# A change to a kernel

A Trainium2 kernel in raw Bass. Each change is traced through the code before it is run; then its result is given, and at the end why.

## The inputs

The reference program's inputs, by name, type and shape:

~~~text
dense_ctx: float32 [1024, 16]
ids: int32 [1024, 32]
tbl_0: float32 [1000, 64]
tbl_1: float32 [125000, 64]
tbl_2: float32 [1000, 64]
tbl_3: float32 [1250, 64]
tbl_4: float32 [1000, 64]
tbl_5: float32 [125000, 64]
tbl_6: float32 [1250, 64]
tbl_7: float32 [1000, 64]
tbl_8: float32 [1250, 64]
tbl_9: float32 [1000, 64]
tbl_10: float32 [12500, 64]
tbl_11: float32 [1000, 64]
tbl_12: float32 [12500, 64]
tbl_13: float32 [1250, 64]
tbl_14: float32 [1250, 64]
tbl_15: float32 [1250, 64]
tbl_16: float32 [12500, 64]
tbl_17: float32 [125000, 64]
tbl_18: float32 [1000, 64]
tbl_19: float32 [1250, 64]
tbl_20: float32 [1000, 64]
tbl_21: float32 [12500, 64]
tbl_22: float32 [1000, 64]
tbl_23: float32 [1000, 64]
tbl_24: float32 [12500, 64]
tbl_25: float32 [1000, 64]
tbl_26: float32 [12500, 64]
tbl_27: float32 [1000, 64]
tbl_28: float32 [1250, 64]
tbl_29: float32 [12500, 64]
tbl_30: float32 [1000, 64]
tbl_31: float32 [1000, 64]
W_top1: float32 [512, 512]
b_top1: float32 [512]
W_top2: float32 [512, 256]
b_top2: float32 [256]
W_top3: float32 [256, 1]
L0_rec_kernel: float32 [64, 496, 64]
~~~

## The kernel

This version passes the check below.

~~~python
import concourse.bass as bass
from concourse import mybir
from contextlib import ExitStack
BATCH, FIELDS, EMBED, CTX = 1024, 32, 64, 16
H1, H2 = 512, 256
P = 128
BT = BATCH // P
HALVES = 2
HB = BATCH // HALVES
FIRST = [0] * (FIELDS + 1)
for _c in range(1, FIELDS):
    FIRST[_c + 1] = FIRST[_c] + (_c + 1) // 2
TILES = FIRST[FIELDS]
BANK_TILES = P // 2
BANKS = TILES // BANK_TILES
GROUP = 4
FIELD_OF = [c for c in range(1, FIELDS) for _ in range((c + 1) // 2)]
SPARE = [c for c in range(1, FIELDS, 2)]
CHUNK = 8
CHUNKS = TILES // CHUNK
K_SLOTS, RAW_SLOTS = 4, 2
ROW_SLOTS = 3
MOV_SLOTS = 2
PSUM_SLOTS = 2
PROD_SLOTS = 8
PAIR_AHEAD, SPLIT_AHEAD = 7, 5
GATHER_BOUND = 12
def pair_at(c):
    if c <= GATHER_BOUND:
        return FIRST[c] - 1
    return max(FIRST[c] - PAIR_AHEAD, FIRST[c - 1] + 1) - 1
def split_at(c):
    if c <= GATHER_BOUND:
        return FIRST[c] - 1
    return max(FIRST[c] - SPLIT_AHEAD, FIRST[c - 1] + 1) - 1
def lo_at(c):
    return min(split_at(c) + 1, FIRST[c] - 1)
def chunk_at(k):
    return -1 if k < K_SLOTS else CHUNK * (k - K_SLOTS + 1) + 1
def pairs_until(c):
    return c // 2 + 1
def build(nc, ids, tables, kmat, ctx_t, w1, b1, w2, b2, w3, out):
    f32, f32r, i32 = mybir.dt.float32, mybir.dt.float32r, mybir.dt.int32
    ALU, ACT = mybir.AluOpType, mybir.ActivationFunctionType
    ctx = ExitStack()
    with ctx:
        def sb(name, shape, dt=f32):
            return ctx.enter_context(nc.sbuf_tensor(name, shape, dt))
        def sem(name):
            return ctx.enter_context(nc.semaphore(name))
        idx = sb("idx", [P, BT * FIELDS], i32)
        rows = sb("rows", [P, ROW_SLOTS, BT, 2, EMBED])
        twice = sb("twice", [P, MOV_SLOTS, BT, 2, EMBED])
        k_raw = sb("k_raw", [P, RAW_SLOTS, CHUNK * P])
        k_split = sb("k_split", [P, K_SLOTS, CHUNK * P], f32r)
        mov_hi = sb("mov_hi", [P, MOV_SLOTS, BATCH], f32r)
        mov_lo = sb("mov_lo", [P, MOV_SLOTS, BATCH], f32r)
        pairs = sb("pairs", [P, FIELDS // 2, BATCH])
        prod = sb("prod", [P, PROD_SLOTS, BATCH])
        z = sb("z", [P, BANKS, BATCH])
        ctx_rows = sb("ctx_rows", [P, BANKS, BATCH])
        ident = sb("ident", [P, P])
        pick = sb("pick", [P, 62])
        w1_sb = sb("w1_sb", [P, BANKS, H1])
        w2_sb = sb("w2_sb", [P, H1 // P, H2])
        w3_sb = sb("w3_sb", [P, H2 // P])
        b1_sb = sb("b1_sb", [P, H1 // P])
        b2_sb = sb("b2_sb", [P, H2 // P])
        y_sb = sb("y_sb", [1, BATCH])
        h1 = prod[:, 0:4, :]
        h2 = prod[:, 4:6, :]
        psum = ctx.enter_context(nc.psum_tensor("psum", [P, 8, HB], f32))
        tile_ps = [psum[:, 2 * s:2 * s + 2, :] for s in range(PSUM_SLOTS)]
        turn_ps = psum[:, 4:6, :].rearrange("p h b -> p (h b)")
        z_ps = psum[:, 6:8, :]
        idx_loaded = sem("idx_loaded")
        rows_loaded = [sem(f"rows_loaded{s}") for s in range(2 * ROW_SLOTS)]
        raw_loaded = [sem(f"raw_loaded{s}") for s in range(RAW_SLOTS)]
        weights_loaded = sem("weights_loaded")
        ctx_zeroed = sem("ctx_zeroed")
        ctx_loaded = sem("ctx_loaded")
        ident_blank = sem("ident_blank")
        pick_blank = sem("pick_blank")
        consts_set = sem("consts_set")
        k_hi_done = sem("k_hi_done")
        k_lo_done = sem("k_lo_done")
        doubled = sem("doubled")
        pair_turned = sem("pair_turned")
        field_turned = sem("field_turned")
        pair_done = sem("pair_done")
        mov_hi_done = sem("mov_hi_done")
        mov_lo_done = sem("mov_lo_done")
        tile_done = sem("tile_done")
        prod_done = sem("prod_done")
        summed = sem("summed")
        z_done = sem("z_done")
        h1_ps_done = sem("h1_ps_done")
        h1_done = sem("h1_done")
        h2_ps_done = sem("h2_ps_done")
        h2_done = sem("h2_done")
        y_ps_done = sem("y_ps_done")
        y_done = sem("y_done")
        stored = sem("stored")
        block = ctx.enter_context(nc.Block())
        @block.sync
        def _(sp):
            sp.dma_start(idx[:, :], ids).then_inc(idx_loaded, 16)
            for k in range(CHUNKS):
                if k >= RAW_SLOTS:
                    sp.wait_ge(k_lo_done, k - RAW_SLOTS + 1)
                for half in range(2):
                    sp.dma_start(k_raw[64 * half:64 * half + 64, k % RAW_SLOTS, :],
                                 kmat[:, k * CHUNK * P:(k + 1) * CHUNK * P]).then_inc(raw_loaded[k % RAW_SLOTS], 16)
                if k == 3:
                    for dst, src in ((w1_sb[:, :, :], w1.rearrange("(k p) f -> p k f", p=P)),
                                     (w2_sb[:, :, :], w2.rearrange("(k p) f -> p k f", p=P)),
                                     (w3_sb[:, :], w3), (b1_sb[:, :], b1), (b2_sb[:, :], b2)):
                        sp.dma_start(dst, src).then_inc(weights_loaded, 16)
                    sp.wait_ge(ctx_zeroed, 1)
                    for n, c in enumerate(SPARE):
                        tile = FIRST[c + 1] - 1
                        row = 32 * (tile % GROUP) + 2 * (tile % BANK_TILES // GROUP) + 1
                        sp.dma_start(ctx_rows[row:row + 1, tile // BANK_TILES, :],
                                     ctx_t[n:n + 1, :]).then_inc(ctx_loaded, 16)
            sp.wait_ge(y_done, HALVES)
            sp.dma_start(out.rearrange("b one -> one b"), y_sb[:, :]).then_inc(stored, 16)
            sp.wait_ge(stored, 16)
        @block.gpsimd
        def _(pool):
            nc.gpsimd.memset(ident[:, :], 0.0).then_inc(ident_blank, 1)
            pool.wait_ge(ident_blank, 1)
            nc.gpsimd.affine_select(out=ident[:, :], in_=ident[:, :], compare_op=ALU.not_equal, fill=1.0, base=0,
                                    pattern=[[-1, P]], channel_multiplier=1).then_inc(consts_set, 1)
            pool.wait_ge(idx_loaded, 16)
            for f in range(FIELDS):
                if f >= 2 * ROW_SLOTS:
                    before = f - 2 * ROW_SLOTS
                    pool.wait_ge(pair_turned, pairs_until(before))
                    if before:
                        pool.wait_ge(doubled, before)
                for t in range(BT):
                    nc.gpsimd.indirect_dma_start(
                        out=rows[:, f // 2 % ROW_SLOTS, t, f % 2, :], out_offset=None, in_=tables[f],
                        in_offset=bass.IndirectOffsetOnAxis(ap=idx[:, f * BT + t:f * BT + t + 1], axis=0),
                    ).then_inc(rows_loaded[f % (2 * ROW_SLOTS)], 16)
        @block.tensor
        def _(pe):
            def transpose_pair(c):
                for f in (c - 1, c):
                    pe.wait_ge(rows_loaded[f % (2 * ROW_SLOTS)], 16 * BT * (f // (2 * ROW_SLOTS) + 1))
                if c > 1:
                    pe.wait_ge(mov_lo_done, c - 1)
                for t in range(BT):
                    two_fields = rows[:, c // 2 % ROW_SLOTS, t, :, :].rearrange("p f j -> p (f j)")
                    last = nc.tensor.transpose(turn_ps[:, t * P:(t + 1) * P], two_fields, ident[:, :])
                last.then_inc(pair_turned, 1)
            def transpose_field(c):
                pe.wait_ge(doubled, c)
                if c % 2:
                    pe.wait_ge(pair_done, pairs_until(c))
                else:
                    pe.wait_ge(mov_lo_done, c - 1)
                for t in range(BT):
                    same_field = twice[:, c % MOV_SLOTS, t, :, :].rearrange("p f j -> p (f j)")
                    last = nc.tensor.transpose(turn_ps[:, t * P:(t + 1) * P], same_field, ident[:, :])
                last.then_inc(field_turned, 1)
            def prepare(after):
                for c in range(1, FIELDS):
                    if c % 2 and pair_at(c) == after:
                        transpose_pair(c)
                    if split_at(c) == after:
                        transpose_field(c)
            def sum_group(group, half):
                bank_first = group % (BANK_TILES // GROUP) == 0
                if bank_first:
                    pe.wait_ge(z_done, HALVES * (group // (BANK_TILES // GROUP)))
                t = group % (BANK_TILES // GROUP)
                pe.wait_ge(prod_done, GROUP * (group + 1))
                for g in range(GROUP):
                    last = nc.tensor.matmul(z_ps[32 * g:32 * g + 32, half, :], pick[:, 30 - 2 * t:62 - 2 * t],
                                            prod[:, (GROUP * group + g) % PROD_SLOTS, half * HB:(half + 1) * HB],
                                            start=bank_first, stop=t == BANK_TILES // GROUP - 1)
                last.then_inc(summed, 1)
            pe.wait_ge(consts_set, 3)
            prepare(-1)
            for n in range(TILES):
                c = FIELD_OF[n]
                if n == FIRST[c]:
                    pe.wait_ge(mov_lo_done, c)
                if n % CHUNK == 0:
                    pe.wait_ge(k_lo_done, n // CHUNK + 1)
                if n >= PSUM_SLOTS:
                    pe.wait_ge(prod_done, n - PSUM_SLOTS + 1)
                k_tile = k_split[:, n // CHUNK % K_SLOTS, n % CHUNK * P:(n % CHUNK + 1) * P]
                for half in range(HALVES):
                    b = slice(half * HB, (half + 1) * HB)
                    nc.tensor.matmul(tile_ps[n % PSUM_SLOTS][:, half, :], k_tile, mov_hi[:, c % MOV_SLOTS, b],
                                     start=True, stop=False)
                    last = nc.tensor.matmul(tile_ps[n % PSUM_SLOTS][:, half, :], k_tile, mov_lo[:, c % MOV_SLOTS, b],
                                            start=False, stop=True)
                last.then_inc(tile_done, 1)
                if n % GROUP in (1, 3) and n >= GROUP:
                    sum_group(n // GROUP - 1, n % GROUP // 2)
                prepare(n)
            for half in range(HALVES):
                sum_group(TILES // GROUP - 1, half)
            pe.wait_ge(weights_loaded, 5 * 16)
            pe.wait_ge(z_done, HALVES * BANKS)
            pe.wait_ge(prod_done, TILES)
            for half in range(HALVES):
                b = slice(half * HB, (half + 1) * HB)
                for m in range(H1 // P):
                    for k in range(BANKS):
                        last = nc.tensor.matmul(psum[:, 4 * half + m, :], w1_sb[:, k, m * P:(m + 1) * P], z[:, k, b],
                                                start=k == 0, stop=k == BANKS - 1)
                    last.then_inc(h1_ps_done, 1)
            for half in range(HALVES):
                b = slice(half * HB, (half + 1) * HB)
                pe.wait_ge(h1_done, H1 // P * (half + 1))
                for m in range(H2 // P):
                    for k in range(H1 // P):
                        last = nc.tensor.matmul(psum[:, 4 * half + m, :], w2_sb[:, k, m * P:(m + 1) * P], h1[:, k, b],
                                                start=k == 0, stop=k == H1 // P - 1)
                    last.then_inc(h2_ps_done, 1)
            for half in range(HALVES):
                b = slice(half * HB, (half + 1) * HB)
                pe.wait_ge(h2_done, H2 // P * (half + 1))
                for k in range(H2 // P):
                    last = nc.tensor.matmul(psum[0:1, 4 * half + 2, :], w3_sb[:, k:k + 1], h2[:, k, b],
                                            start=k == 0, stop=k == H2 // P - 1)
                last.then_inc(y_ps_done, 1)
        @block.scalar
        def _(act):
            def round_chunk(k):
                act.wait_ge(raw_loaded[k % RAW_SLOTS], 32 * (k // RAW_SLOTS + 1))
                if k >= K_SLOTS:
                    act.wait_ge(tile_done, CHUNK * (k - K_SLOTS + 1))
                nc.scalar.copy(k_split[:, k % K_SLOTS, :], k_raw[:, k % RAW_SLOTS, :]).then_inc(k_hi_done, 1)
            def double_field(c):
                act.wait_ge(rows_loaded[c % (2 * ROW_SLOTS)], 16 * BT * (c // (2 * ROW_SLOTS) + 1))
                if c > MOV_SLOTS:
                    act.wait_ge(field_turned, c - MOV_SLOTS)
                field = rows[:, c // 2 % ROW_SLOTS, :, c % 2, :]
                nc.scalar.copy(twice[:, c % MOV_SLOTS, :, :, :],
                               field.unsqueeze(2).broadcast_to([P, BT, 2, EMBED])).then_inc(doubled, 1)
            def keep_pair(c):
                act.wait_ge(pair_turned, pairs_until(c))
                nc.scalar.copy(pairs[:, c // 2, :], turn_ps).then_inc(pair_done, 1)
            def round_field(c):
                act.wait_ge(field_turned, c)
                if c > MOV_SLOTS:
                    act.wait_ge(tile_done, FIRST[c - MOV_SLOTS + 1])
                nc.scalar.copy(mov_hi[:, c % MOV_SLOTS, :], turn_ps).then_inc(mov_hi_done, 1)
            for n in range(-1, TILES):
                for k in range(CHUNKS):
                    if chunk_at(k) - 2 == n or (n == -1 and chunk_at(k) == -1):
                        round_chunk(k)
                for c in range(1, FIELDS):
                    if pair_at(c) == n:
                        double_field(c)
                    if c % 2 and pair_at(c) == n:
                        keep_pair(c)
                    if split_at(c) == n:
                        round_field(c)
            for half in range(HALVES):
                b = slice(half * HB, (half + 1) * HB)
                for m in range(H1 // P):
                    act.wait_ge(h1_ps_done, H1 // P * half + m + 1)
                    nc.scalar.activation(h1[:, m, b], psum[:, 4 * half + m, :], ACT.Relu,
                                         bias=b1_sb[:, m:m + 1]).then_inc(h1_done, 1)
            for half in range(HALVES):
                b = slice(half * HB, (half + 1) * HB)
                for m in range(H2 // P):
                    act.wait_ge(h2_ps_done, H2 // P * half + m + 1)
                    nc.scalar.activation(h2[:, m, b], psum[:, 4 * half + m, :], ACT.Relu,
                                         bias=b2_sb[:, m:m + 1]).then_inc(h2_done, 1)
            for half in range(HALVES):
                act.wait_ge(y_ps_done, half + 1)
                nc.scalar.copy(y_sb[:, half * HB:(half + 1) * HB], psum[0:1, 4 * half + 2, :]).then_inc(y_done, 1)
        @block.vector
        def _(dve):
            def finish_chunk(k):
                dve.wait_ge(k_hi_done, k + 1)
                lo = k_split[64:128, k % K_SLOTS, :]
                nc.vector.tensor_tensor(lo, k_raw[64:128, k % RAW_SLOTS, :], lo.bitcast(f32),
                                        ALU.subtract).then_inc(k_lo_done, 1)
            def finish_field(c):
                dve.wait_ge(mov_hi_done, c)
                nc.vector.tensor_tensor(mov_lo[:, c % MOV_SLOTS, :], turn_ps, mov_hi[:, c % MOV_SLOTS, :].bitcast(f32),
                                        ALU.subtract).then_inc(mov_lo_done, 1)
            def read_bank(bank):
                groups = HALVES * BANK_TILES // GROUP * (bank + 1)
                for half in range(HALVES):
                    b = slice(half * HB, (half + 1) * HB)
                    dve.wait_ge(summed, groups - 1 + half)
                    nc.vector.tensor_tensor(z[:, bank, b], z_ps[:, half, :], ctx_rows[:, bank, b],
                                            ALU.add).then_inc(z_done, 1)
            nc.vector.memset(pick[:, :], 0.0).then_inc(pick_blank, 1)
            dve.wait_ge(pick_blank, 1)
            nc.vector.memset(pick[0:64, 30:31], 1.0).then_inc(consts_set, 1)
            nc.vector.memset(pick[64:128, 31:32], 1.0).then_inc(consts_set, 1)
            nc.vector.memset(ctx_rows[:, :, :], 0.0).then_inc(ctx_zeroed, 1)
            for n in range(-1, TILES):
                if n >= 0:
                    c = FIELD_OF[n]
                    k = n - FIRST[c]
                    dve.wait_ge(tile_done, n + 1)
                    if n == FIRST[c] and c % 2:
                        dve.wait_ge(pair_done, pairs_until(c))
                    if n >= PROD_SLOTS:
                        dve.wait_ge(summed, HALVES * ((n - PROD_SLOTS) // GROUP + 1))
                    nc.vector.tensor_tensor(prod[:, n % PROD_SLOTS, :],
                                            tile_ps[n % PSUM_SLOTS].rearrange("p h b -> p (h b)"), pairs[:, k, :],
                                            ALU.mult).then_inc(prod_done, 1)
                for k in range(CHUNKS):
                    if chunk_at(k) == n:
                        finish_chunk(k)
                for c in range(1, FIELDS):
                    if lo_at(c) == n:
                        finish_field(c)
                if n % BANK_TILES == GROUP - 1 and n > GROUP:
                    if n < 2 * BANK_TILES:
                        dve.wait_ge(ctx_loaded, 16 * len(SPARE))
                    read_bank(n // BANK_TILES - 1)
            read_bank(BANKS - 1)
def kernel(ids, dense_ctx, W_top1, b_top1, W_top2, b_top2, W_top3, L0_rec_kernel, **tables):
    import numpy as np
    import concourse.bacc as bacc
    from concourse.bass_utils import run_bass_kernel_spmd
    slots, spare = [], []
    for c in range(1, FIELDS):
        for r in range(c + c % 2):
            if r < c:
                slots.append(r * FIELDS - r * (r + 1) // 2 + c - r - 1)
            else:
                spare.append(len(slots))
                slots.append(-1)
    kept = np.array([s for s, p in enumerate(slots) if p >= 0])
    pair = np.array([p for p in slots if p >= 0])
    K = np.asarray(L0_rec_kernel)
    kmat = np.zeros((EMBED, len(slots), EMBED), K.dtype)
    kmat[:, kept] = K[:, pair]
    tile = np.arange(len(slots)) // 2
    place = P * (tile // BANK_TILES) + 32 * (tile % GROUP) + 2 * (tile % BANK_TILES // GROUP) + np.arange(len(slots)) % 2
    W1 = np.asarray(W_top1)
    w1 = np.zeros_like(W1)
    w1[place[kept]] = W1[pair]
    w1[place[np.array(spare)]] = W1[len(pair):]
    arrays = {
        "ids": np.ascontiguousarray(np.asarray(ids).reshape(BT, P, FIELDS).transpose(1, 2, 0).reshape(P, FIELDS * BT)),
        "kmat": kmat.reshape(EMBED, -1),
        "ctx_t": np.ascontiguousarray(np.asarray(dense_ctx).T),
        "w1": w1,
        "b1": np.ascontiguousarray(np.asarray(b_top1).reshape(-1, P).T),
        "w2": np.ascontiguousarray(np.asarray(W_top2)),
        "b2": np.ascontiguousarray(np.asarray(b_top2).reshape(-1, P).T),
        "w3": np.ascontiguousarray(np.asarray(W_top3).reshape(-1, P).T),
    }
    for f in range(FIELDS):
        arrays[f"tbl_{f}"] = np.ascontiguousarray(np.asarray(tables[f"tbl_{f}"]))
    nc = bacc.Bacc("TRN2", target_bir_lowering=False, num_devices=1)
    ap = {name: nc.dram_tensor(f"{name}_dram", a.shape, mybir.dt.from_np(a.dtype), kind="ExternalInput").ap()
          for name, a in arrays.items()}
    out = nc.dram_tensor("y_dram", (BATCH, 1), mybir.dt.float32, kind="ExternalOutput").ap()
    build(nc, ap["ids"], [ap[f"tbl_{f}"] for f in range(FIELDS)], ap["kmat"], ap["ctx_t"],
          ap["w1"], ap["b1"], ap["w2"], ap["b2"], ap["w3"], out)
    result = run_bass_kernel_spmd(nc, [{f"{name}_dram": a for name, a in arrays.items()}], core_ids=[0])
    return result.results[0]["y_dram"]
~~~

## The check

Each version is built for the chip and then run in the instruction-level simulator with its race detector on. The run must end, and the outputs must be finite and agree with the reference within bounds. A version can fail by a data race, a semaphore race, a deadlock, NaN or inf, wrong values, a read of memory that it has not written, or a refusal by the build. The simulator fills memory that was never written with NaN and refuses most reads of bytes that still belong to an earlier tile.

## Change 1, to the kernel above

~~~diff
--- before.py
+++ after.py
@@ -14,31 +14,85 @@
 BANK_TILES = P // 2
 BANKS = TILES // BANK_TILES
 GROUP = 4
-FIELD_OF = [c for c in range(1, FIELDS) for _ in range((c + 1) // 2)]
+BANK_GROUPS = BANK_TILES // 4
+GROUP = 4
+GROUPS = TILES // GROUP
 SPARE = [c for c in range(1, FIELDS, 2)]
+HT = BT // HALVES
+C0 = 20
 CHUNK = 8
 CHUNKS = TILES // CHUNK
-K_SLOTS, RAW_SLOTS = 4, 2
+K_SLOTS = -(-FIRST[C0] // CHUNK)
+RAW_SLOTS = 2
 ROW_SLOTS = 3
 MOV_SLOTS = 2
-PSUM_SLOTS = 2
+PSUM_SLOTS = 3
 PROD_SLOTS = 8
-PAIR_AHEAD, SPLIT_AHEAD = 7, 5
-GATHER_BOUND = 12
-def pair_at(c):
-    if c <= GATHER_BOUND:
-        return FIRST[c] - 1
-    return max(FIRST[c] - PAIR_AHEAD, FIRST[c - 1] + 1) - 1
-def split_at(c):
-    if c <= GATHER_BOUND:
-        return FIRST[c] - 1
-    return max(FIRST[c] - SPLIT_AHEAD, FIRST[c - 1] + 1) - 1
-def lo_at(c):
-    return min(split_at(c) + 1, FIRST[c] - 1)
-def chunk_at(k):
-    return -1 if k < K_SLOTS else CHUNK * (k - K_SLOTS + 1) + 1
-def pairs_until(c):
-    return c // 2 + 1
+STEPS = ([(c, (0,)) for c in range(1, C0)] + [(c, (1,)) for c in range(1, C0)]
+         + [(c, (0, 1)) for c in range(C0, FIELDS)])
+LOADS = ([(f, (0,)) for f in range(C0)] + [(f, (1,)) for f in range(C0)]
+         + [(f, (0, 1)) for f in range(C0, FIELDS)])
+LOAD_OF = [LOADS.index(step) for step in STEPS]
+UNITS = [(s, n) for s, (c, _) in enumerate(STEPS) for n in range(FIRST[c], FIRST[c + 1])]
+UNIT_OF = {(n, h): u for u, (s, n) in enumerate(UNITS) for h in STEPS[s][1]}
+FIRST_UNIT = [next(u for u, (s, _) in enumerate(UNITS) if s == step) for step in range(len(STEPS))] + [len(UNITS)]
+CHUNK_FIRST = [min(u for u, (_, n) in enumerate(UNITS) if n // CHUNK == k) for k in range(CHUNKS)]
+CHUNK_LAST = [max(u for u, (_, n) in enumerate(UNITS) if n // CHUNK == k) for k in range(CHUNKS)]
+def plan():
+    after = [[] for _ in range(len(UNITS) + 8)]
+    def put(u, *step):
+        after[max(u, 0)].append(step)
+    for s, (c, halves) in enumerate(STEPS):
+        first, before = FIRST_UNIT[s], FIRST_UNIT[max(s - 1, 0)] + 1
+        waits_for_gather = len(halves) == 1 and c <= (PACED[halves[0]])
+        pair_lead, field_lead, lo_lead = (0, 0, 0) if waits_for_gather else LEAD[len(halves)]
+        at = max(first - pair_lead, min(before, first))
+        put(at, "double", s)
+        if c % 2:
+            put(at, "pair", s)
+        at = max(first - field_lead, min(before, first))
+        put(at, "field", s)
+        put(max(first - lo_lead, at), "lo", s)
+    for k in range(CHUNKS):
+        at = CHUNK_FIRST[k] - CHUNK_LEAD
+        if k >= K_SLOTS:
+            at = max(at, CHUNK_LAST[k - K_SLOTS] + 2)
+        put(at, "round", k)
+        put(max(at + 2, 0) if at > 0 else 0, "finish", k)
+    for g in range(GROUPS):
+        for h in range(HALVES):
+            u = UNIT_OF[GROUP * g + GROUP - 1, h]
+            both = len(STEPS[UNITS[u][0]][1]) == 2
+            u += 3 if h == 0 or not both else 5
+            put(min(u, len(UNITS)), "sum", g, h)
+            if g % BANK_GROUPS == BANK_GROUPS - 1:
+                put(min(u, len(UNITS)), "read", g // BANK_GROUPS, h)
+    order = []
+    for u in range(len(after)):
+        order += after[u]
+        if u < len(UNITS):
+            order.append(("tile", u))
+    return order
+PACED = (14, 14)
+LEAD = {1: (12, 9, 8), 2: (8, 6, 5)}
+CHUNK_LEAD = 20
+ORDER = plan()
+NUMBER = {}
+for _step in ORDER:
+    NUMBER[_step] = sum(1 for k in NUMBER if k[0] == _step[0]) + 1
+PSUM_USES = [step for step in ORDER if step[0] in ("tile", "pair", "field")]
+PSUM_SLOT = {step: n % PSUM_SLOTS for n, step in enumerate(PSUM_USES)}
+CTX_TILES = [FIRST[c + 1] - 1 for c in SPARE]
+assert [k[1] for k in ORDER if k[0] == "field"] == list(range(len(STEPS)))
+assert [k[1] for k in ORDER if k[0] == "finish"] == list(range(CHUNKS))
+def pairs_until(load):
+    return load // 2 + 1
+def steps_until(load):
+    return sum(1 for n in LOAD_OF if n <= load)
+def rows_count(load):
+    return 16 * HT * sum(len(LOADS[n][1]) for n in range(load % (2 * ROW_SLOTS), load + 1, 2 * ROW_SLOTS))
+def spans(halves):
+    return slice(halves[0] * HB, (halves[-1] + 1) * HB)
 def build(nc, ids, tables, kmat, ctx_t, w1, b1, w2, b2, w3, out):
     f32, f32r, i32 = mybir.dt.float32, mybir.dt.float32r, mybir.dt.int32
     ALU, ACT = mybir.AluOpType, mybir.ActivationFunctionType
@@ -50,7 +104,7 @@
             return ctx.enter_context(nc.semaphore(name))
         idx = sb("idx", [P, BT * FIELDS], i32)
         rows = sb("rows", [P, ROW_SLOTS, BT, 2, EMBED])
-        twice = sb("twice", [P, MOV_SLOTS, BT, 2, EMBED])
+        twice = sb("twice", [P, BT, 2, EMBED])
         k_raw = sb("k_raw", [P, RAW_SLOTS, CHUNK * P])
         k_split = sb("k_split", [P, K_SLOTS, CHUNK * P], f32r)
         mov_hi = sb("mov_hi", [P, MOV_SLOTS, BATCH], f32r)
@@ -58,27 +112,30 @@
         pairs = sb("pairs", [P, FIELDS // 2, BATCH])
         prod = sb("prod", [P, PROD_SLOTS, BATCH])
         z = sb("z", [P, BANKS, BATCH])
-        ctx_rows = sb("ctx_rows", [P, BANKS, BATCH])
         ident = sb("ident", [P, P])
         pick = sb("pick", [P, 62])
-        w1_sb = sb("w1_sb", [P, BANKS, H1])
-        w2_sb = sb("w2_sb", [P, H1 // P, H2])
         w3_sb = sb("w3_sb", [P, H2 // P])
         b1_sb = sb("b1_sb", [P, H1 // P])
         b2_sb = sb("b2_sb", [P, H2 // P])
-        y_sb = sb("y_sb", [1, BATCH])
+        w1_sb = k_raw[:, :, :].rearrange("p s (k f) -> p (s k) f", f=H1)
+        w2_sb = rows[:, :, :, :, :].rearrange("p s t f j -> p (s t f j)")[:, 0:H1 // P * H2].rearrange(
+            "p (k f) -> p k f", f=H2)
         h1 = prod[:, 0:4, :]
         h2 = prod[:, 4:6, :]
+        y_sb = prod[0:1, 6, :]
         psum = ctx.enter_context(nc.psum_tensor("psum", [P, 8, HB], f32))
-        tile_ps = [psum[:, 2 * s:2 * s + 2, :] for s in range(PSUM_SLOTS)]
-        turn_ps = psum[:, 4:6, :].rearrange("p h b -> p (h b)")
-        z_ps = psum[:, 6:8, :]
+        z_ps = psum[:, 2 * PSUM_SLOTS:2 * PSUM_SLOTS + HALVES, :]
+        def slot(step, width):
+            s = 2 * PSUM_SLOT[step]
+            return psum[:, s:s + 2, :].rearrange("p h b -> p (h b)")[:, 0:width]
         idx_loaded = sem("idx_loaded")
         rows_loaded = [sem(f"rows_loaded{s}") for s in range(2 * ROW_SLOTS)]
         raw_loaded = [sem(f"raw_loaded{s}") for s in range(RAW_SLOTS)]
-        weights_loaded = sem("weights_loaded")
-        ctx_zeroed = sem("ctx_zeroed")
+        small_loaded = sem("small_loaded")
+        w1_loaded = sem("w1_loaded")
+        w2_loaded = sem("w2_loaded")
         ctx_loaded = sem("ctx_loaded")
+        last_ctx_loaded = sem("last_ctx_loaded")
         ident_blank = sem("ident_blank")
         pick_blank = sem("pick_blank")
         consts_set = sem("consts_set")
@@ -104,129 +161,159 @@
         block = ctx.enter_context(nc.Block())
         @block.sync
         def _(sp):
-            sp.dma_start(idx[:, :], ids).then_inc(idx_loaded, 16)
-            for k in range(CHUNKS):
-                if k >= RAW_SLOTS:
-                    sp.wait_ge(k_lo_done, k - RAW_SLOTS + 1)
+            def load_chunk(k):
                 for half in range(2):
                     sp.dma_start(k_raw[64 * half:64 * half + 64, k % RAW_SLOTS, :],
                                  kmat[:, k * CHUNK * P:(k + 1) * CHUNK * P]).then_inc(raw_loaded[k % RAW_SLOTS], 16)
-                if k == 3:
-                    for dst, src in ((w1_sb[:, :, :], w1.rearrange("(k p) f -> p k f", p=P)),
-                                     (w2_sb[:, :, :], w2.rearrange("(k p) f -> p k f", p=P)),
-                                     (w3_sb[:, :], w3), (b1_sb[:, :], b1), (b2_sb[:, :], b2)):
-                        sp.dma_start(dst, src).then_inc(weights_loaded, 16)
-                    sp.wait_ge(ctx_zeroed, 1)
-                    for n, c in enumerate(SPARE):
-                        tile = FIRST[c + 1] - 1
-                        row = 32 * (tile % GROUP) + 2 * (tile % BANK_TILES // GROUP) + 1
-                        sp.dma_start(ctx_rows[row:row + 1, tile // BANK_TILES, :],
-                                     ctx_t[n:n + 1, :]).then_inc(ctx_loaded, 16)
+            sp.dma_start(idx[:, :], ids).then_inc(idx_loaded, 16)
+            for k in range(RAW_SLOTS):
+                load_chunk(k)
+            for dst, src in ((w3_sb[:, :], w3), (b1_sb[:, :], b1), (b2_sb[:, :], b2)):
+                sp.dma_start(dst, src).then_inc(small_loaded, 16)
+            for step in ORDER:
+                if step[0] == "finish" and step[1] + RAW_SLOTS < CHUNKS:
+                    sp.wait_ge(k_lo_done, step[1] + 1)
+                    load_chunk(step[1] + RAW_SLOTS)
+                if step[0] == "read":
+                    bank, h = step[1:]
+                    sp.wait_ge(z_done, NUMBER[step])
+                    for n, tile in enumerate(CTX_TILES):
+                        if tile // BANK_TILES == bank:
+                            row = 32 * (tile % GROUP) + 2 * (tile % BANK_TILES // GROUP) + 1
+                            sp.dma_start(z[row:row + 1, bank, spans((h,))], ctx_t[n:n + 1, spans((h,))]).then_inc(
+                                last_ctx_loaded if bank == BANKS - 1 else ctx_loaded, 16)
+                if step == ("finish", CHUNKS - 1):
+                    sp.wait_ge(k_lo_done, CHUNKS)
+                    sp.dma_start(w1_sb, w1.rearrange("(k p) f -> p k f", p=P)).then_inc(w1_loaded, 16)
+                if step == ("field", len(STEPS) - 1):
+                    sp.wait_ge(pair_turned, pairs_until(len(LOADS) - 1))
+                    sp.wait_ge(doubled, len(STEPS))
+                    sp.dma_start(w2_sb, w2.rearrange("(k p) f -> p k f", p=P)).then_inc(w2_loaded, 16)
             sp.wait_ge(y_done, HALVES)
-            sp.dma_start(out.rearrange("b one -> one b"), y_sb[:, :]).then_inc(stored, 16)
+            sp.dma_start(out.rearrange("b one -> one b"), y_sb).then_inc(stored, 16)
             sp.wait_ge(stored, 16)
         @block.gpsimd
         def _(pool):
+            def gather(load):
+                f, halves = LOADS[load]
+                before = load - 2 * ROW_SLOTS
+                if before >= 0:
+                    pool.wait_ge(pair_turned, pairs_until(before))
+                    if steps_until(before):
+                        pool.wait_ge(doubled, steps_until(before))
+                for h in halves:
+                    for t in range(h * HT, (h + 1) * HT):
+                        nc.gpsimd.indirect_dma_start(
+                            out=rows[:, load // 2 % ROW_SLOTS, t, load % 2, :], out_offset=None, in_=tables[f],
+                            in_offset=bass.IndirectOffsetOnAxis(ap=idx[:, f * BT + t:f * BT + t + 1], axis=0),
+                        ).then_inc(rows_loaded[load % (2 * ROW_SLOTS)], 16)
+            pool.wait_ge(idx_loaded, 16)
+            gather(0)
+            gather(1)
             nc.gpsimd.memset(ident[:, :], 0.0).then_inc(ident_blank, 1)
             pool.wait_ge(ident_blank, 1)
             nc.gpsimd.affine_select(out=ident[:, :], in_=ident[:, :], compare_op=ALU.not_equal, fill=1.0, base=0,
                                     pattern=[[-1, P]], channel_multiplier=1).then_inc(consts_set, 1)
-            pool.wait_ge(idx_loaded, 16)
-            for f in range(FIELDS):
-                if f >= 2 * ROW_SLOTS:
-                    before = f - 2 * ROW_SLOTS
-                    pool.wait_ge(pair_turned, pairs_until(before))
-                    if before:
-                        pool.wait_ge(doubled, before)
-                for t in range(BT):
-                    nc.gpsimd.indirect_dma_start(
-                        out=rows[:, f // 2 % ROW_SLOTS, t, f % 2, :], out_offset=None, in_=tables[f],
-                        in_offset=bass.IndirectOffsetOnAxis(ap=idx[:, f * BT + t:f * BT + t + 1], axis=0),
-                    ).then_inc(rows_loaded[f % (2 * ROW_SLOTS)], 16)
+            for load in range(2, 2 * ROW_SLOTS):
+                gather(load)
+            for step in ORDER:
+                if step[0] == "field":
+                    load = LOAD_OF[step[1]]
+                    for n in ((load - 1, load) if load % 2 else ()):
+                        if n + 2 * ROW_SLOTS < len(LOADS):
+                            gather(n + 2 * ROW_SLOTS)
         @block.tensor
         def _(pe):
-            def transpose_pair(c):
-                for f in (c - 1, c):
-                    pe.wait_ge(rows_loaded[f % (2 * ROW_SLOTS)], 16 * BT * (f // (2 * ROW_SLOTS) + 1))
-                if c > 1:
-                    pe.wait_ge(mov_lo_done, c - 1)
-                for t in range(BT):
-                    two_fields = rows[:, c // 2 % ROW_SLOTS, t, :, :].rearrange("p f j -> p (f j)")
-                    last = nc.tensor.transpose(turn_ps[:, t * P:(t + 1) * P], two_fields, ident[:, :])
+            def wait_slot(step):
+                n = PSUM_USES.index(step) - PSUM_SLOTS
+                if n >= 0:
+                    done = {"tile": prod_done, "pair": pair_done, "field": mov_lo_done}[PSUM_USES[n][0]]
+                    pe.wait_ge(done, NUMBER[PSUM_USES[n]])
+            def transpose_pair(step):
+                load, halves = LOAD_OF[step[1]], STEPS[step[1]][1]
+                for n in (load - 1, load):
+                    pe.wait_ge(rows_loaded[n % (2 * ROW_SLOTS)], rows_count(n))
+                wait_slot(step)
+                for n, t in enumerate(range(halves[0] * HT, (halves[-1] + 1) * HT)):
+                    two_fields = rows[:, load // 2 % ROW_SLOTS, t, :, :].rearrange("p f j -> p (f j)")
+                    last = nc.tensor.transpose(slot(step, BATCH)[:, n * P:(n + 1) * P], two_fields, ident[:, :])
                 last.then_inc(pair_turned, 1)
-            def transpose_field(c):
-                pe.wait_ge(doubled, c)
-                if c % 2:
-                    pe.wait_ge(pair_done, pairs_until(c))
-                else:
-                    pe.wait_ge(mov_lo_done, c - 1)
-                for t in range(BT):
-                    same_field = twice[:, c % MOV_SLOTS, t, :, :].rearrange("p f j -> p (f j)")
-                    last = nc.tensor.transpose(turn_ps[:, t * P:(t + 1) * P], same_field, ident[:, :])
+            def transpose_field(step):
+                pe.wait_ge(doubled, step[1] + 1)
+                wait_slot(step)
+                for n in range(HT * len(STEPS[step[1]][1])):
+                    same_field = twice[:, n, :, :].rearrange("p f j -> p (f j)")
+                    last = nc.tensor.transpose(slot(step, BATCH)[:, n * P:(n + 1) * P], same_field, ident[:, :])
                 last.then_inc(field_turned, 1)
-            def prepare(after):
-                for c in range(1, FIELDS):
-                    if c % 2 and pair_at(c) == after:
-                        transpose_pair(c)
-                    if split_at(c) == after:
-                        transpose_field(c)
-            def sum_group(group, half):
-                bank_first = group % (BANK_TILES // GROUP) == 0
-                if bank_first:
-                    pe.wait_ge(z_done, HALVES * (group // (BANK_TILES // GROUP)))
-                t = group % (BANK_TILES // GROUP)
-                pe.wait_ge(prod_done, GROUP * (group + 1))
-                for g in range(GROUP):
-                    last = nc.tensor.matmul(z_ps[32 * g:32 * g + 32, half, :], pick[:, 30 - 2 * t:62 - 2 * t],
-                                            prod[:, (GROUP * group + g) % PROD_SLOTS, half * HB:(half + 1) * HB],
-                                            start=bank_first, stop=t == BANK_TILES // GROUP - 1)
+            def make_tile(step):
+                u = step[1]
+                s, tile = UNITS[u]
+                halves = STEPS[s][1]
+                if u == FIRST_UNIT[s]:
+                    pe.wait_ge(mov_lo_done, s + 1)
+                if u == CHUNK_FIRST[tile // CHUNK]:
+                    pe.wait_ge(k_lo_done, tile // CHUNK + 1)
+                wait_slot(step)
+                k_tile = k_split[:, tile // CHUNK % K_SLOTS, tile % CHUNK * P:(tile % CHUNK + 1) * P]
+                for n in range(len(halves)):
+                    b = slice(n * HB, (n + 1) * HB)
+                    nc.tensor.matmul(slot(step, BATCH)[:, b], k_tile, mov_hi[:, s % MOV_SLOTS, b],
+                                     start=True, stop=False)
+                    last = nc.tensor.matmul(slot(step, BATCH)[:, b], k_tile, mov_lo[:, s % MOV_SLOTS, b],
+                                            start=False, stop=True)
+                last.then_inc(tile_done, 1)
+            def sum_group(step):
+                group, h = step[1:]
+                t = group % BANK_GROUPS
+                if t == 0 and group:
+                    pe.wait_ge(z_done, NUMBER["read", group // BANK_GROUPS - 1, h])
+                units = [UNIT_OF[GROUP * group + g, h] for g in range(GROUP)]
+                pe.wait_ge(prod_done, units[-1] + 1)
+                for g, u in enumerate(units):
+                    n = STEPS[UNITS[u][0]][1].index(h)
+                    last = nc.tensor.matmul(z_ps[32 * g:32 * g + 32, h, :], pick[:, 30 - 2 * t:62 - 2 * t],
+                                            prod[:, u % PROD_SLOTS, n * HB:(n + 1) * HB],
+                                            start=t == 0, stop=t == BANK_GROUPS - 1)
                 last.then_inc(summed, 1)
             pe.wait_ge(consts_set, 3)
-            prepare(-1)
-            for n in range(TILES):
-                c = FIELD_OF[n]
-                if n == FIRST[c]:
-                    pe.wait_ge(mov_lo_done, c)
-                if n % CHUNK == 0:
-                    pe.wait_ge(k_lo_done, n // CHUNK + 1)
-                if n >= PSUM_SLOTS:
-                    pe.wait_ge(prod_done, n - PSUM_SLOTS + 1)
-                k_tile = k_split[:, n // CHUNK % K_SLOTS, n % CHUNK * P:(n % CHUNK + 1) * P]
-                for half in range(HALVES):
-                    b = slice(half * HB, (half + 1) * HB)
-                    nc.tensor.matmul(tile_ps[n % PSUM_SLOTS][:, half, :], k_tile, mov_hi[:, c % MOV_SLOTS, b],
-                                     start=True, stop=False)
-                    last = nc.tensor.matmul(tile_ps[n % PSUM_SLOTS][:, half, :], k_tile, mov_lo[:, c % MOV_SLOTS, b],
-                                            start=False, stop=True)
-                last.then_inc(tile_done, 1)
-                if n % GROUP in (1, 3) and n >= GROUP:
-                    sum_group(n // GROUP - 1, n % GROUP // 2)
-                prepare(n)
+            for step in ORDER:
+                if step[0] == "pair":
+                    transpose_pair(step)
+                if step[0] == "field":
+                    transpose_field(step)
+                if step[0] == "tile":
+                    make_tile(step)
+                if step[0] == "sum":
+                    sum_group(step)
+            def layer1(half, m, k):
+                return nc.tensor.matmul(psum[:, 4 * half + m, :], w1_sb[:, k, m * P:(m + 1) * P],
+                                        z[:, k, spans((half,))], start=k == 0, stop=k == BANKS - 1)
+            pe.wait_ge(w1_loaded, 16)
+            pe.wait_ge(prod_done, len(UNITS))
+            pe.wait_ge(ctx_loaded, 16 * HALVES * sum(t // BANK_TILES < BANKS - 1 for t in CTX_TILES))
+            for m in range(H1 // P):
+                for k in range(BANKS - 1):
+                    layer1(0, m, k)
+            pe.wait_ge(last_ctx_loaded, 16 * HALVES * sum(t // BANK_TILES == BANKS - 1 for t in CTX_TILES))
+            for m in range(H1 // P):
+                layer1(0, m, BANKS - 1).then_inc(h1_ps_done, 1)
+            for m in range(H1 // P):
+                for k in range(BANKS):
+                    last = layer1(1, m, k)
+                last.then_inc(h1_ps_done, 1)
+            pe.wait_ge(w2_loaded, 16)
+            pe.wait_ge(small_loaded, 3 * 16)
             for half in range(HALVES):
-                sum_group(TILES // GROUP - 1, half)
-            pe.wait_ge(weights_loaded, 5 * 16)
-            pe.wait_ge(z_done, HALVES * BANKS)
-            pe.wait_ge(prod_done, TILES)
-            for half in range(HALVES):
-                b = slice(half * HB, (half + 1) * HB)
-                for m in range(H1 // P):
-                    for k in range(BANKS):
-                        last = nc.tensor.matmul(psum[:, 4 * half + m, :], w1_sb[:, k, m * P:(m + 1) * P], z[:, k, b],
-                                                start=k == 0, stop=k == BANKS - 1)
-                    last.then_inc(h1_ps_done, 1)
-            for half in range(HALVES):
-                b = slice(half * HB, (half + 1) * HB)
                 pe.wait_ge(h1_done, H1 // P * (half + 1))
                 for m in range(H2 // P):
                     for k in range(H1 // P):
-                        last = nc.tensor.matmul(psum[:, 4 * half + m, :], w2_sb[:, k, m * P:(m + 1) * P], h1[:, k, b],
-                                                start=k == 0, stop=k == H1 // P - 1)
+                        last = nc.tensor.matmul(psum[:, 4 * half + m, :], w2_sb[:, k, m * P:(m + 1) * P],
+                                                h1[:, k, spans((half,))], start=k == 0, stop=k == H1 // P - 1)
                     last.then_inc(h2_ps_done, 1)
             for half in range(HALVES):
-                b = slice(half * HB, (half + 1) * HB)
                 pe.wait_ge(h2_done, H2 // P * (half + 1))
                 for k in range(H2 // P):
-                    last = nc.tensor.matmul(psum[0:1, 4 * half + 2, :], w3_sb[:, k:k + 1], h2[:, k, b],
+                    last = nc.tensor.matmul(psum[0:1, 4 * half + 2, :], w3_sb[:, k:k + 1], h2[:, k, spans((half,))],
                                             start=k == 0, stop=k == H2 // P - 1)
                 last.then_inc(y_ps_done, 1)
         @block.scalar
@@ -234,49 +321,57 @@
             def round_chunk(k):
                 act.wait_ge(raw_loaded[k % RAW_SLOTS], 32 * (k // RAW_SLOTS + 1))
                 if k >= K_SLOTS:
-                    act.wait_ge(tile_done, CHUNK * (k - K_SLOTS + 1))
+                    act.wait_ge(tile_done, CHUNK_LAST[k - K_SLOTS] + 1)
                 nc.scalar.copy(k_split[:, k % K_SLOTS, :], k_raw[:, k % RAW_SLOTS, :]).then_inc(k_hi_done, 1)
-            def double_field(c):
-                act.wait_ge(rows_loaded[c % (2 * ROW_SLOTS)], 16 * BT * (c // (2 * ROW_SLOTS) + 1))
-                if c > MOV_SLOTS:
-                    act.wait_ge(field_turned, c - MOV_SLOTS)
-                field = rows[:, c // 2 % ROW_SLOTS, :, c % 2, :]
-                nc.scalar.copy(twice[:, c % MOV_SLOTS, :, :, :],
-                               field.unsqueeze(2).broadcast_to([P, BT, 2, EMBED])).then_inc(doubled, 1)
-            def keep_pair(c):
-                act.wait_ge(pair_turned, pairs_until(c))
-                nc.scalar.copy(pairs[:, c // 2, :], turn_ps).then_inc(pair_done, 1)
-            def round_field(c):
-                act.wait_ge(field_turned, c)
-                if c > MOV_SLOTS:
-                    act.wait_ge(tile_done, FIRST[c - MOV_SLOTS + 1])
-                nc.scalar.copy(mov_hi[:, c % MOV_SLOTS, :], turn_ps).then_inc(mov_hi_done, 1)
-            for n in range(-1, TILES):
-                for k in range(CHUNKS):
-                    if chunk_at(k) - 2 == n or (n == -1 and chunk_at(k) == -1):
-                        round_chunk(k)
-                for c in range(1, FIELDS):
-                    if pair_at(c) == n:
-                        double_field(c)
-                    if c % 2 and pair_at(c) == n:
-                        keep_pair(c)
-                    if split_at(c) == n:
-                        round_field(c)
+            def double_field(s):
+                load, halves = LOAD_OF[s], STEPS[s][1]
+                act.wait_ge(rows_loaded[load % (2 * ROW_SLOTS)], rows_count(load))
+                if s:
+                    act.wait_ge(field_turned, s)
+                tiles = HT * len(halves)
+                field = rows[:, load // 2 % ROW_SLOTS, halves[0] * HT:(halves[-1] + 1) * HT, load % 2, :]
+                nc.scalar.copy(twice[:, 0:tiles, :, :],
+                               field.unsqueeze(2).broadcast_to([P, tiles, 2, EMBED])).then_inc(doubled, 1)
+            def keep_pair(step):
+                c, halves = STEPS[step[1]]
+                act.wait_ge(pair_turned, NUMBER[step])
+                nc.scalar.copy(pairs[:, c // 2, spans(halves)], slot(step, HB * len(halves))).then_inc(pair_done, 1)
+            def round_field(step):
+                s = step[1]
+                act.wait_ge(field_turned, s + 1)
+                if s >= MOV_SLOTS:
+                    act.wait_ge(tile_done, FIRST_UNIT[s - MOV_SLOTS + 1])
+                width = HB * len(STEPS[s][1])
+                nc.scalar.copy(mov_hi[:, s % MOV_SLOTS, 0:width], slot(step, width)).then_inc(mov_hi_done, 1)
+            def read_bank(step):
+                bank, h = step[1:]
+                act.wait_ge(summed, NUMBER["sum", BANK_GROUPS * (bank + 1) - 1, h])
+                nc.scalar.copy(z[:, bank, spans((h,))], z_ps[:, h, :]).then_inc(z_done, 1)
+            for step in ORDER:
+                if step[0] == "round":
+                    round_chunk(step[1])
+                if step[0] == "double":
+                    double_field(step[1])
+                if step[0] == "pair":
+                    keep_pair(step)
+                if step[0] == "field":
+                    round_field(step)
+                if step[0] == "read":
+                    read_bank(step)
+            act.wait_ge(small_loaded, 3 * 16)
             for half in range(HALVES):
-                b = slice(half * HB, (half + 1) * HB)
                 for m in range(H1 // P):
                     act.wait_ge(h1_ps_done, H1 // P * half + m + 1)
-                    nc.scalar.activation(h1[:, m, b], psum[:, 4 * half + m, :], ACT.Relu,
+                    nc.scalar.activation(h1[:, m, spans((half,))], psum[:, 4 * half + m, :], ACT.Relu,
                                          bias=b1_sb[:, m:m + 1]).then_inc(h1_done, 1)
             for half in range(HALVES):
-                b = slice(half * HB, (half + 1) * HB)
                 for m in range(H2 // P):
                     act.wait_ge(h2_ps_done, H2 // P * half + m + 1)
-                    nc.scalar.activation(h2[:, m, b], psum[:, 4 * half + m, :], ACT.Relu,
+                    nc.scalar.activation(h2[:, m, spans((half,))], psum[:, 4 * half + m, :], ACT.Relu,
                                          bias=b2_sb[:, m:m + 1]).then_inc(h2_done, 1)
             for half in range(HALVES):
                 act.wait_ge(y_ps_done, half + 1)
-                nc.scalar.copy(y_sb[:, half * HB:(half + 1) * HB], psum[0:1, 4 * half + 2, :]).then_inc(y_done, 1)
+                nc.scalar.copy(y_sb[:, spans((half,))], psum[0:1, 4 * half + 2, :]).then_inc(y_done, 1)
         @block.vector
         def _(dve):
             def finish_chunk(k):
@@ -284,45 +379,36 @@
                 lo = k_split[64:128, k % K_SLOTS, :]
                 nc.vector.tensor_tensor(lo, k_raw[64:128, k % RAW_SLOTS, :], lo.bitcast(f32),
                                         ALU.subtract).then_inc(k_lo_done, 1)
-            def finish_field(c):
-                dve.wait_ge(mov_hi_done, c)
-                nc.vector.tensor_tensor(mov_lo[:, c % MOV_SLOTS, :], turn_ps, mov_hi[:, c % MOV_SLOTS, :].bitcast(f32),
+            def finish_field(s):
+                dve.wait_ge(mov_hi_done, s + 1)
+                width = HB * len(STEPS[s][1])
+                hi = mov_hi[:, s % MOV_SLOTS, 0:width].bitcast(f32)
+                nc.vector.tensor_tensor(mov_lo[:, s % MOV_SLOTS, 0:width], slot(("field", s), width), hi,
                                         ALU.subtract).then_inc(mov_lo_done, 1)
-            def read_bank(bank):
-                groups = HALVES * BANK_TILES // GROUP * (bank + 1)
-                for half in range(HALVES):
-                    b = slice(half * HB, (half + 1) * HB)
-                    dve.wait_ge(summed, groups - 1 + half)
-                    nc.vector.tensor_tensor(z[:, bank, b], z_ps[:, half, :], ctx_rows[:, bank, b],
-                                            ALU.add).then_inc(z_done, 1)
+            def multiply(step):
+                u = step[1]
+                s, tile = UNITS[u]
+                c, halves = STEPS[s]
+                dve.wait_ge(tile_done, u + 1)
+                if u == FIRST_UNIT[s] and c % 2:
+                    dve.wait_ge(pair_done, NUMBER["pair", s])
+                if u >= PROD_SLOTS:
+                    old_step, old_tile = UNITS[u - PROD_SLOTS]
+                    dve.wait_ge(summed, NUMBER["sum", old_tile // GROUP, STEPS[old_step][1][-1]])
+                width = HB * len(halves)
+                nc.vector.tensor_tensor(prod[:, u % PROD_SLOTS, 0:width], slot(step, width),
+                                        pairs[:, tile - FIRST[c], spans(halves)], ALU.mult).then_inc(prod_done, 1)
             nc.vector.memset(pick[:, :], 0.0).then_inc(pick_blank, 1)
             dve.wait_ge(pick_blank, 1)
             nc.vector.memset(pick[0:64, 30:31], 1.0).then_inc(consts_set, 1)
             nc.vector.memset(pick[64:128, 31:32], 1.0).then_inc(consts_set, 1)
-            nc.vector.memset(ctx_rows[:, :, :], 0.0).then_inc(ctx_zeroed, 1)
-            for n in range(-1, TILES):
-                if n >= 0:
-                    c = FIELD_OF[n]
-                    k = n - FIRST[c]
-                    dve.wait_ge(tile_done, n + 1)
-                    if n == FIRST[c] and c % 2:
-                        dve.wait_ge(pair_done, pairs_until(c))
-                    if n >= PROD_SLOTS:
-                        dve.wait_ge(summed, HALVES * ((n - PROD_SLOTS) // GROUP + 1))
-                    nc.vector.tensor_tensor(prod[:, n % PROD_SLOTS, :],
-                                            tile_ps[n % PSUM_SLOTS].rearrange("p h b -> p (h b)"), pairs[:, k, :],
-                                            ALU.mult).then_inc(prod_done, 1)
-                for k in range(CHUNKS):
-                    if chunk_at(k) == n:
-                        finish_chunk(k)
-                for c in range(1, FIELDS):
-                    if lo_at(c) == n:
-                        finish_field(c)
-                if n % BANK_TILES == GROUP - 1 and n > GROUP:
-                    if n < 2 * BANK_TILES:
-                        dve.wait_ge(ctx_loaded, 16 * len(SPARE))
-                    read_bank(n // BANK_TILES - 1)
-            read_bank(BANKS - 1)
+            for step in ORDER:
+                if step[0] == "finish":
+                    finish_chunk(step[1])
+                if step[0] == "lo":
+                    finish_field(step[1])
+                if step[0] == "tile":
+                    multiply(step)
 def kernel(ids, dense_ctx, W_top1, b_top1, W_top2, b_top2, W_top3, L0_rec_kernel, **tables):
     import numpy as np
     import concourse.bacc as bacc
~~~

### Trace

1. The diff, in order.
   - Constants: `C0 = 20`, `K_SLOTS = -(-FIRST[C0] // CHUNK)`, `PSUM_SLOTS = 3`, and a global `ORDER` replace the `*_at` functions. Fields below 20 run once per batch half, the rest on both halves.
   - SBUF: `twice` has one slot, and `ctx_rows` is gone. `w1_sb` is a view of `k_raw`, `w2_sb` of `rows`, and `y_sb` of `prod`.
   - PSUM: pair, field and tile results rotate over banks 0-5, with `z_ps` in 6-7.
   - sync: chunk loads, context rows sent by DMA straight into `z`, late `w1` and `w2`.
   - gpsimd: gathers follow `ORDER`.
   - tensor: `wait_slot`, sums per half, layer 1 split around `last_ctx_loaded`.
   - scalar: `read_bank` moves here. vector: `multiply`, with `read_bank` removed.

2. Space. `FIRST[20]` is 100, so `K_SLOTS` is 13. Bytes per partition:
   - idx 1024, rows 12288, twice 4096, k_raw 8192, k_split 53248: 78848.
   - mov_hi and mov_lo 16384, pairs 65536, prod 32768, z 16384: 209920.
   - ident 512, pick 248, small weights 32: 210712.

   The Trainium skill's SBUF page gives about 208 KiB usable on trn2. That leaves about 2,100, enough for padding to 32 bytes too. PSUM uses exactly 8 banks.

3. Tables. STEPS has 19 + 19 + 12 = 50 entries, LOADS 52, UNITS 100 + 100 + 156 = 356. `LOAD_OF` is c, then 20 + c, then 20 + c, so load parity equals field parity. Loads 20 (field 0, half 1) and 0 have no step and are read only by a pair. `PACED` and `LEAD` are set before `plan()` is called.

4. Can a step sit before its predecessor in ORDER? Double s sits at `max(first - pair_lead, min(before, first))`, at least FIRST_UNIT[s-1]+1, while lo s-1 sits at or before FIRST_UNIT[s-1]. For c = 15, first is 56 and before is 50, so double, pair, field and lo all land at 50. Chunks 0-2 give round, finish in turn at 0; chunk 3 gives 4 and 6; chunk 12 gives 76 and 78; chunk 13 gives 184 and 186; chunk 31 gives 328 and 330. Both asserts hold.

5. Chunk slots. Chunk 13 reuses slot 0 after `tile_done` reaches CHUNK_LAST[0]+1 = 108, which covers the second pass over tiles 0-7. Chunk 12 spans tiles 96-103, last unit 203. Chunk 25 reuses its slot at position 280, waiting for 204. A raw slot is reloaded only after `k_lo_done`, and that subtraction follows the round. Each raw semaphore's full 32-step was waited before the next load, so no early count can pass.

6. Gathers. Loads 0-5 go first, then `gather(n + 2 * ROW_SLOTS)` for n = 0..45 in order, from the odd fields. Load 6 waits `pair_turned` 1; load 7 waits `pair_turned` 1 and `doubled` 1. Load 26 reuses load 20's place after pair 11 was turned, the only reader. Load 51 has residue 3: seven single and two double loads, 11 * 64 = 704, as `rows_count` gives. Every waiter of the older count has passed before the semaphore grows again.

7. `twice` with one slot: does double s overwrite unread bytes? `act.wait_ge(field_turned, s)` closes that, since field s-1's transposes finished. `mov_hi` for s waits `tile_done` FIRST_UNIT[s-1], which means every tile of s-2. Those tiles themselves needed `mov_lo_done`, so the vector read of `mov_hi` is also past.

8. PSUM slots. Use n waits for the consumer of use n-3: `prod_done`, `pair_done` or `mov_lo_done`, numbered in ORDER. Could PE wait for a lo step that vector reaches only after a later tile? Field lead 9 and lo lead 8 (or 6 and 5) leave at most one tile between. The sequence is field, tile, lo, tile, tile, and the last reuses the slot with lo already earlier. The ordering is acyclic.

9. Sums and prod. Unit u reuses slot u % 8 after unit u-8's group is summed. With group end L, the first reuse is L+5. Sums stand before tile L+3, or before tile L+5 for half 1 of a double step, so they precede it. Tile 100 is a group boundary, so no group mixes modes. Unit 200 waits group 23 of half 1, placed at 198. At the end, sum(30,1) precedes sum(31,0), read(3,0), sum(31,1), read(3,1), all at 356.

10. `z_ps`. Group 16 of half h has `start` true and waits `NUMBER["read", 0, h]`, so scalar's read is over. The four matmuls use different quadrants, and the PSUM page of the Trainium skill makes the zero region the bank times the quadrants written, so each start clears only its own. Half 0 stops at group 24 through pass two, and resumes at 25 in its own bank. `read_bank` copies the complete 128 rows.

11. Pairs. Half 0 and half 1 are written separately, before their first readers; c = 20 reads slots 0-9, both halves filled by c = 19. c = 21 waits its own number. Slots 0-9 have each half written once.

12. Context rows. The spare kernel blocks are zero, so replacing the row equals the old addition. sync waits `z_done` for exactly that bank and half before the DMA. Tiles are 0, 3, 8, 15, 24, 35, 48, 63 | 80, 99, 120 | 143, 168 | 195, 224, 255, so every bank has one. Tensor waits 16*2*13 = 416 and 96, all increments of each semaphore. PE has no direct `z_done` wait now; the DMA was issued after scalar's copy, so its completion carries that order.

13. Aliases. `w1_sb` lands after `k_lo_done` 32, when both k_raw slots are read out. `w2_sb` covers the first 1024 floats, rows slot 0 exactly, and waits 26 turned pairs and 50 doublings; loads 48 and 49 were its last. `y_sb` is prod slot 6, written after all sums and outside h1 and h2.

14. Tail. Layer 1 half 0 opens four groups in banks 0-3, one per bank, so no `start` clears another. prod_done 356 means those banks are consumed. Half 1 enters banks 6-7 only after `last_ctx_loaded`, hence after scalar's final z reads. h1 overwrites prod after `h1_ps_done`, behind the sums; the tensor page says matmuls complete in program order. Layer 2 waits 4 and 8 of `h1_done`; the output bank 4*half+2 is then read out.

15. Weighing. No fault was found. The riskiest access is tensor's read of `z` without a direct wait on `z_done`; it is closed by `sp.wait_ge(z_done, NUMBER[step])` before each context DMA and by the two full-count waits. The slot rotation is next, closed by `wait_slot`. The forecast is that this version passes.

Verdict before the run: it passes the check (chance of passing: 88 in 100).

### Result

The version passed the check.

## Why change 1 passed

A near version deadlocked:

~~~text
DeadlockException: Deadlock detected!
simulate(): machine quiescent with 38 timeline(s) still parked — deadlock:
  core 0 I-174: parked on SemWait { wait: SyncWait { sync_type: semaphore, id: 120, ant_name: Some("pair_turned"), wait_mode: sem_ge_imm, wait_value: Some(26), wait_reg: None }, receive_overhead_ns: 0 }
  core 0 I-3386: parked on SemWait { wait: SyncWait { sync_type: semaphore, id: 126, ant_name: Some("prod_done"), wait_mode: sem_ge_imm, wait_value: Some(315), wait_reg: None }, receive_overhead_ns: 29 }
[cut]
~~~

From that version to this one:

~~~diff
--- before.py
+++ after.py
@@ -183,11 +183,11 @@
                             sp.dma_start(z[row:row + 1, bank, spans((h,))], ctx_t[n:n + 1, spans((h,))]).then_inc(
                                 last_ctx_loaded if bank == BANKS - 1 else ctx_loaded, 16)
-                    if bank == BANKS - 2 and h == HALVES - 1:
-                        sp.wait_ge(pair_turned, pairs_until(len(LOADS) - 1))
-                        sp.wait_ge(doubled, len(STEPS))
-                        sp.dma_start(w2_sb, w2.rearrange("(k p) f -> p k f", p=P)).then_inc(w2_loaded, 16)
                 if step == ("finish", CHUNKS - 1):
                     sp.wait_ge(k_lo_done, CHUNKS)
                     sp.dma_start(w1_sb, w1.rearrange("(k p) f -> p k f", p=P)).then_inc(w1_loaded, 16)
+                if step == ("field", len(STEPS) - 1):
+                    sp.wait_ge(pair_turned, pairs_until(len(LOADS) - 1))
+                    sp.wait_ge(doubled, len(STEPS))
+                    sp.dma_start(w2_sb, w2.rearrange("(k p) f -> p k f", p=P)).then_inc(w2_loaded, 16)
             sp.wait_ge(y_done, HALVES)
             sp.dma_start(out.rearrange("b one -> one b"), y_sb).then_inc(stored, 16)
~~~

The easiest place to break is the sync queue's late `w2_sb` load. The queue runs `ORDER` in sequence, so a blocking wait there stops every later `load_chunk`.

In the passing version the waits for `pair_turned` 26 and `doubled` 50 stand at `("field", len(STEPS) - 1)`, position 334. The last pair and the last double sit at 332. The last chunk load, chunk 31, follows `finish` 29 at 314. Nothing those waits need is still to be issued by sync.

The near version put the same waits after `read` of bank 2, half 1, at 296. `finish` 26 (290) has loaded chunk 28, but `finish` 27 (298), which loads chunk 29, is behind the wait. Scalar then stops at `round` 29 (312). Vector stops at `finish` 29 (314), having multiplied through unit 313, so `prod_done` is 314. Tensor at tile 317 needs the slot of tile 314.

That matches the message: one instruction is parked on `pair_turned` 26, another on `prod_done` 315. The value 315 is no multiple of four, so it comes from `wait_slot`, not `sum_group`. The other parked timelines are cut.

The deciding rule comes from the code: an in-order queue must not wait on work that needs its own later instructions.

On a chip. No chip run of this version is shown, and a pass in the simulator leaves that open.

The trace in hindsight. The forecast was right, but no step closed the risk shown by the near version. Step 13 recounts the `w2_sb` waits (26 and 50) as protection of bytes only. Step 8's "The ordering is acyclic" covers PSUM slots, without sync's waits against its later chunk loads.

Step 9 is false in "sum(30,1) precedes sum(31,0)": with 256 tiles and `GROUP` 4 the last groups are 62 and 63. Step 12 is false in "PE has no direct `z_done` wait now": `sum_group` has `pe.wait_ge(z_done, NUMBER["read", group // BANK_GROUPS - 1, h])`; only the layer 1 tail has none. The other counts hold. The pass settles the space total and, for the simulator, the absence of a hang.

To carry over. When a load into reused memory is moved onto a queue that also feeds the main loop, place its blocking wait in the step order and check that every producer it waits for can finish using only what that queue issued earlier.
